# A change to a kernel

A Trainium2 kernel in raw Bass. Each change is traced through the code before it is run; then its result is given, and at the end why.

## The inputs

From the reference program:

~~~python
kernel_name = 'mk_flamingo_gated_d1_seqx_r8_3ce19a'
~~~

The reference program's inputs, by name, type and shape:

~~~text
x: float32 [64, 64, 128]
ctx_1024: float32 [64, 64, 128]
mask_Bx1xS2_if1: int32 [64, 1, 64]
g_xattn: float32 [1]
g_ffn: float32 [1]
L0_xattn_Wq: float32 [128, 128]
L0_xattn_bq: float32 [128]
L0_xattn_Wk: float32 [128, 128]
L0_xattn_bk: float32 [128]
L0_xattn_Wv: float32 [128, 128]
L0_xattn_bv: float32 [128]
L0_xattn_Wo: float32 [128, 128]
L0_xattn_bo: float32 [128]
L0_ffn_W1: float32 [8, 128, 512]
L0_ffn_b1: float32 [8, 512]
L0_ffn_W2: float32 [8, 512, 128]
L0_ffn_b2: float32 [8, 128]
L0_ffn_Wr: float32 [128, 8]
L0_ffn_br: float32 [8]
~~~

## The kernel

This version passes the check below. Parts that the changes do not touch are left out, as marked.

~~~python
import math
from contextlib import ExitStack
import numpy as np
import concourse.bass as bass
from concourse import mybir
F32 = mybir.dt.float32
F16 = mybir.dt.float16
I32 = mybir.dt.int32
ALU = mybir.AluOpType
ACT = mybir.ActivationFunctionType
AX = mybir.AxisListType
PE_ENGINE, SP_ENGINE = mybir.EngineType.PE, mybir.EngineType.SP
P = 128
B, S, D = 64, 64, 128
H, HD = 16, 8
T = B * S // P
NE, FF = 8, 512
FC = FF // P
NS = T + NE - 1
NA = 4
STK = 32
ROW_MASK = 25
MASKED = -60000.0
SCALE = 1.0 / math.sqrt(HD)
EPS = 1e-5
OUT_OF_RANGE = 8192
RING = 4
GOT = 6
W_SCALE = 64.0
QX = D + NE
ROW = 144
R_LOGIT, R_MEAN, R_VAR, R_STD, R_GATE, R_ID = 128, 136, 137, 138, 139, 140
CAP = 33 * P
SORTED = NE * CAP + P
GRP = 4
CHUNKS = ((0, 4), (4, 8), (8, 16), (16, 24), (24, 32))
GROUPS = ((0, 8), (8, 16), (16, 24), (24, 30), (30, 32))
LAST_LAG = 9
C_ID, C_COS, C_SIN, C_IOTA, C_REV, C_POW, C_EPS, NCF = 0, 128, 136, 144, 184, 192, 193, 194
K_ID, K_TRI, K_ONE, K_EXP, K_SEL, K_BASE, NCH = 0, 128, 256, 384, 1408, 2432, 2440
def constants():
    f = np.zeros((P, NCF), np.float32)
    h = np.zeros((P, NCH), np.float16)
    r = np.arange(P)
    f[:, C_ID:C_ID + P] = np.eye(P)
    half = HD // 2
    div = np.exp(np.arange(half, dtype=np.float32) * np.float32(-(math.log(10000.0) / half)))
    ang = (np.arange(S, dtype=np.float32)[:, None] * div[None, :]).astype(np.float32)
    cos, sin = np.cos(ang.astype(np.float64)), np.sin(ang.astype(np.float64))
    c = np.repeat(cos, 2, axis=1)
    s = np.stack([-sin, sin], axis=-1).reshape(S, HD)
    f[:, C_COS:C_COS + HD] = np.tile(c, (P // S, 1))
    f[:, C_SIN:C_SIN + HD] = np.tile(s, (P // S, 1))
    f[:, C_IOTA:C_IOTA + NS] = np.arange(NS)[None, :]
    f[:, C_REV:C_REV + NE] = NE - np.arange(NE)[None, :]
    f[:, C_POW] = -0.5
    f[:, C_EPS] = EPS
    h[:, K_ID:K_ID + P] = np.eye(P)
    h[:, K_TRI:K_TRI + P] = r[:, None] < r[None, :]
    h[:, K_ONE:K_ONE + P] = 1
    e = h[:, K_EXP:K_EXP + NE * P].reshape(P, NE, P)
    for i in range(NE):
        e[i, i, :] = 1
        e[32 + i, i, :] = 1
    sel = h[:, K_SEL:K_SEL + 8 * P].reshape(P, 8, P)
    for j in range(8):
        for hh in range(2):
            sel[2 * j + hh, j, S * hh:S * hh + S] = -1
    h[:, K_BASE:K_BASE + NE] = (CAP // P) * np.arange(NE)[None, :]
    ids = (P * np.arange(T)[None, :] + r[:, None]).astype(np.int32)
    return f, h, ids
def wait(eng, sem, n):
    if n > 0:
        eng.wait_ge(sem, n)
def alone(eng, passed):
    eng.sem_inc(passed, 1)
def build(nc, x, ctx_t, mask, g_x, g_f, Wq, bq, Wk, bk, Wv, bv, Wo, bo, W1, b1, W2, b2, Wr, br,
          x_t, WoN, const_f, const_h, const_i, rows, out):
    stack = ExitStack()
    with stack:
        def sb(name, shape, dt=F32):
            return stack.enter_context(nc.sbuf_tensor(name, shape, dt))
        def sem(name):
            return stack.enter_context(nc.semaphore(name))
        cf = sb("cf", [P, NCF])
# ... lines 86 to 123 left out
        br_bc = sb("br_bc", [P, NE])
# ... lines 125 to 132 left out
        x_all = sb("x_all", [P, T, ROW])
# ... lines 134 to 143 left out
        WIN = 2 * H * STK + 8
# ... lines 145 to 157 left out
        rvar2 = sb("rvar2", [P, T, 1])
        logit = sb("logit", [P, T, NE])
        lmax = sb("lmax", [P, T])
        ldif = sb("ldif", [P, T, NE])
        lexp = sb("lexp", [P, T, NE])
        lsum = sb("lsum", [P, T])
        gate = sb("gate", [P, T])
        eq = sb("eq", [P, T, NE])
        cand = sb("cand", [P, T, NE])
        cmax = sb("cmax", [P, T])
        oh = sb("oh", [P, T, NE], F16)
        ohsum = sb("ohsum", [P, len(GROUPS) + 1, NE], F16)
        ohpart = sb("ohpart", [P, len(GROUPS), NE])
        place = sb("place", [P, T, NE])
        dest = sb("dest", [P, T])
# ... lines 173 to 193 left out
        ps = [stack.enter_context(nc.psum_tensor(f"ps{i}", [P, 1024], F32)) for i in range(4)]
# ... lines 195 to 209 left out
        s_wq, s_wkv, s_wr, s_const, s_cf, s_mk, s_qb, s_kb, s_vo, s_late, s_bld, s_ids = (sem(n) for n in (
            "wq_loaded", "wkv_loaded", "wr_loaded", "const16_loaded", "const32_loaded", "mask_loaded", "query_bias_loaded",
            "key_bias_loaded", "output_weights_loaded", "late_weights_loaded", "expert_biases_loaded", "ids_loaded"))
        s_x = [sem(f"x_loaded{c}") for c in range(len(CHUNKS))]
        s_xt = [sem(f"x_transposed_loaded{c}") for c in range(len(CHUNKS))]
        s_ct = [sem(f"context_loaded{c}") for c in range(len(CHUNKS))]
        s_w1ld = [sem(f"w1_loaded{i}") for i in range(2)]
        s_w2ld, s_w1hi, s_w1lo = sem("w2_loaded"), sem("w1_hi_made"), sem("w1_lo_made")
        (s_avg, s_kz, s_z0, s_z1, s_bq, s_mn, s_mb, s_means, s_wc, s_ks, s_tg, s_prep, s_woT, s_c, s_cs, s_bh, s_idc,
         s_blank, s_warm, s_oh0, s_wow) = (sem(n) for n in (
             "averager_made", "kbd_zeroed", "biases_zeroed", "stacks_zeroed", "key_bias_split", "mask_steps", "mask_made",
             "means_made", "weights_centred", "key_weights_scaled", "gates_ready", "setup_steps", "output_weights_scaled",
             "output_bias_made", "output_bias_split", "expert_biases_split", "ids_copied", "blank_rows_made",
             "gelu_table_loaded", "count_base_ready", "output_router_scaled"))
        s_vz, s_v1, s_kz2, s_cz = sem("value_buffers_zeroed"), sem("value_ones_made"), sem("kbd_second_half_zeroed"), sem("output_bias_zeroed")
        s_wox, s_const2, s_idw, s_zb = sem("output_router_made"), sem("selectors_loaded"), sem("identity_copied"), sem("expert_biases_zeroed")
        kbd_ld = [sem(f"kbd_loaded{i}") for i in range(RING)]
        (bn_s, bn_a, rv1, rs1, qkv_done, qe_ev, lx_ev, k_ev, v_ev, rope1, rope2, rope_done, hi_done, lo_done, mrow,
         stk_done, kT_ev, qT_ev, s_done, mx_done, mxT_done, mxT_ev, st_done, p_rdy, pv_done, o_ev, oT_done, rden_done,
         on_done, onT_done, onT_ev, op_done, x2_done, bn2_s, bn2_a) = (sem(n) for n in (
             "stats", "mean_var", "var_eps", "rstd_made", "projected", "q_scaled", "router_part_copied", "k_copied", "v_copied",
             "rope_cos", "rope_sin", "rope_made", "hi_made", "lo_made", "mask_row_made", "stacks_transposed",
             "kT_copied", "qT_copied", "scores_made", "max_made", "max_transposed", "max_copied", "scoresT_made",
             "probs_made", "pv_made", "o_copied", "o_transposed", "rden_made", "o_normalised", "on_transposed", "on_copied",
             "attn_projected", "x2_made", "stats2", "mean_var2"))
        (g_var, g_std, g_step, g_dif, g_exp, g_oh, g_sum, g_rank, g_dest, g_gate, g_end, g_endi, g_off, g_te, g_read) = (
            sem(n) for n in (
                "route_var_eps", "route_rstd", "route_step", "route_differences", "route_exp", "route_onehot",
                "route_counted", "route_ranks", "route_places", "route_gates", "route_ends", "route_ends_copied",
                "tile_offsets", "tile_experts", "route_ranks_read"))
        g_sent, g_fill = sem("rows_scattered"), sem("blank_rows_stored")
        sp_passed, pool_passed, act_passed = sem("sp_passed"), sem("pool_passed"), sem("act_passed")
        f_z, f_T, f_hi, f_lo, f_h, f_gelu, f_y, f_fin = (sem(n) for n in (
            "ffn_normalised", "ffn_transposed", "ffn_hi", "ffn_lo", "ffn_hidden", "ffn_gelu", "ffn_y", "ffn_final"))
        f_got = [sem(f"ffn_loaded{i}") for i in range(GOT)]
        f_st = [sem(f"ffn_scattered{i}") for i in range(RING)]
        ct_d = ctx_t.rearrange("d (t n) -> d t n", n=P)
        xt_d = x_t.rearrange("d (t n) -> d t n", n=P)
        x_d = x.rearrange("b s d -> (b s) d").rearrange("(t p) d -> p t d", p=P)
        out_d = out.rearrange("b s d -> (b s) d")
        vec = lambda a: a.rearrange("(o n) -> o n", o=1)
        def chunk_of(t):
            return next(c for c, (a, b) in enumerate(CHUNKS) if a <= t < b)
        def heads(a, first, n):
            return a[:, first:first + n * STK].rearrange("p (h r) -> p h r", r=STK)
        def q_stack(par):
            return heads(stk[:, par, :], 0, H)
        def k_stack(par):
            return heads(stk[:, par, :], H * STK + 8, H)
        def over_h(a, n):
            return a.rearrange("p (o d) -> p o d", o=1).broadcast_to([P, n, HD])
        def pipeline(step):
            for i in range(T + LAST_LAG):
                step(i)
        def live(t):
            return 0 <= t < T
        GROUP_AT = {b - 1 + 6: g for g, (a, b) in enumerate(GROUPS)}
        STATS_AT = {i: (4 + 2 * i, 5 + 2 * i) if i < 4 else (i + 8,) for i in range(T - 8)}
        RSTD_AT = {1: 1, 3: 2, 7: 3, 11: 4, 15: 5, 19: 6, 23: 7}
        SCATTER_AT = {**{i: 1 for i in range(16, 32)}, 32: 3, 33: 3, 34: 2}
        EXPERT_AT = {4 + 3 * e: e for e in range(NE)}
        block = stack.enter_context(nc.Block())
        @block.sync
        def _(sp):
            sp.dma_start(wq_t[:, :], Wq).then_inc(s_wq, 16)
            sp.dma_start(wr_n[:, :], Wr).then_inc(s_wr, 16)
            a, b = CHUNKS[0]
            sp.dma_start(x_all[:, a:b, 0:D], x_d[:, a:b, :]).then_inc(s_x[0], 16)
            sp.dma_start(wk_t[:, :], Wk).then_inc(s_wkv, 16)
            sp.dma_start(mask_i[:, :], mask).then_inc(s_mk, 16)
# ... lines 280 to 284 left out
            a, b = CHUNKS[1]
            sp.dma_start(x_all[:, a:b, 0:D], x_d[:, a:b, :]).then_inc(s_x[1], 16)
            sp.dma_start(wo_t[:, :], Wo).then_inc(s_vo, 16)
            sp.dma_start(wo_n[:, :], WoN).then_inc(s_vo, 16)
# ... lines 289 to 291 left out
            sp.dma_start(gates[:, 1:2], vec(g_f).partition_broadcast(P)).then_inc(s_late, 16)
            sp.dma_start(br_bc[:, :], vec(br).partition_broadcast(P)).then_inc(s_late, 16)
            a, b = CHUNKS[2]
            sp.dma_start(x_all[:, a:b, 0:D], x_d[:, a:b, :]).then_inc(s_x[2], 16)
            def rows_of(c):
                a, b = CHUNKS[c]
                sp.dma_start(x_all[:, a:b, 0:D], x_d[:, a:b, :]).then_inc(s_x[c], 16)
            def columns_of(c):
                a, b = CHUNKS[c]
                sp.dma_start(xt_all[:, a:b, :], xt_d[:, a:b, :]).then_inc(s_xt[c], 16)
            def context_of(c):
                a, b = CHUNKS[c]
                sp.dma_start(ct_all[:, a:b, :], ct_d[:, a:b, :]).then_inc(s_ct[c], 16)
            def step(i):
                t = i - 1
                if live(t):
                    s, par = t % RING, t % 2
                    sp.wait_ge(kT_ev, t + 1)
                    alone(sp, sp_passed)
                    if t < RING:
                        sp.wait_ge(s_kz if t < 2 else s_kz2, 1)
                        alone(sp, sp_passed)
                    wait(sp, st_done, t - RING + 1)
                    alone(sp, sp_passed)
                    for g in range(4):
                        r = slice(STK * g, STK * g + STK)
                        sp.dma_start(kbd[r, s, g // 2, :, g % 2, :],
                                     kT[r, par, :, :].rearrange("p a (b k) -> p (a b) k", b=2)).then_inc(kbd_ld[s], 16)
                if i in (3, 9, 15):
                    columns_of(2 + (i - 3) // 6)
                if i in (5, 11, 17):
                    context_of(2 + (i - 5) // 6)
                if i in (6, 12):
                    rows_of(3 + (i - 6) // 6)
                if i == 2:
                    sp.dma_start(ids[:, :], const_i).then_inc(s_ids, 16)
                if i == 14:
                    sp.wait_ge(s_zb, 2)
                    alone(sp, sp_passed)
                    for r in (0, 32):
                        sp.dma_start(b1_f[r:r + NE, :], b1).then_inc(s_bld, 16)
                        sp.dma_start(b2_f[r:r + NE, :], b2).then_inc(s_bld, 16)
                if i in EXPERT_AT:
                    e = EXPERT_AT[i]
                    wait(sp, s_w1lo, e - 1)
                    alone(sp, sp_passed)
                    sp.dma_start(w1_f[:, e % 2, :], W1[e, :, :]).then_inc(s_w1ld[e % 2], 16)
                    sp.dma_start(w2_f[:, e, :, :], W2[e, :, :].rearrange("(c p) d -> p c d", p=P)).then_inc(s_w2ld, 16)
# ... lines 340 to 369 left out
        def _(pool):
# ... lines 371 to 374 left out
            def rstd_of(c):
                ts = slice(c * GRP, (c + 1) * GRP)
                pool.wait_ge(rv1, c + 1)
                pool.tensor_tensor(rstd[:, ts, :], rvar[:, ts, :],
                                   cf[:, C_POW:C_POW + 1].rearrange("p (o n) -> p o n", o=1).broadcast_to([P, GRP, 1]),
                                   ALU.pow).then_inc(rs1, 1)
            def rstd2_of(g):
                a, b = GROUPS[g]
                pool.wait_ge(g_var, g + 1)
                pool.tensor_tensor(x_all[:, a:b, R_STD:R_STD + 1], rvar2[:, a:b, :],
                                   cf[:, C_POW:C_POW + 1].rearrange("p (o n) -> p o n", o=1).broadcast_to([P, b - a, 1]),
                                   ALU.pow).then_inc(g_std, 1)
            rstd_of(0)
            sent = [0]
            def scatter():
                t = sent[0]
                g = next(n for n, (a, b) in enumerate(GROUPS) if a <= t < b)
                pool.wait_ge(g_dest, g + 1)
                pool.wait_ge(g_gate, g + 1)
                alone(pool, pool_passed)
                pool.indirect_dma_start(
                    out=rows, out_offset=bass.IndirectOffsetOnAxis(ap=dest_i[:, t:t + 1], axis=0),
                    in_=x_all[:, t, :], in_offset=None,
                    bounds_check=SORTED - 1, oob_is_err=False).then_inc(g_sent, 16)
                sent[0] += 1
            def step(i):
                t = i - 1
                if live(t):
                    par = t % 2
                    pool.wait_ge(hi_done, 2 * t + 2)
                    wait(pool, stk_done, t - 1)
                    f = rot[:, par, :].rearrange("p (h d) -> p h d", d=HD)
                    win = heads(stk[:, par, :], 0, 2 * H)
                    pool.tensor_tensor(win[:, :, 16:24], f, win[:, :, 8:16], ALU.subtract).then_inc(lo_done, 1)
                for _ in range(SCATTER_AT.get(i, 0)):
                    scatter()
                t = i
                if live(t):
                    par = t % 2
                    pool.wait_ge(qe_ev, t + 1)
                    pool.wait_ge(k_ev, t + 1)
                    wait(pool, hi_done, 2 * t - 2)
                    wait(pool, lo_done, t - 1)
                    f = qk[:, par, :].rearrange("p (h d) -> p h d", d=HD)
                    swapped = qk[:, par, :].rearrange("p (c two) -> p c two", two=2)[:, :, ::-1]
                    sin_p = sin_t.rearrange("p (o c two) -> p o c two", o=1, two=2).broadcast_to([P, 2 * H, HD // 2, 2])
                    pool.tensor_tensor(rot[:, par, :].rearrange("p (h d) -> p h d", d=HD), f, over_h(cos_t, 2 * H),
                                       ALU.mult).then_inc(rope1, 1)
                    pool.tensor_tensor(rot_s[:, par, :].rearrange("p (h c two) -> p h c two", c=HD // 2, two=2),
                                       qk[:, par, :].rearrange("p (h c two) -> p h c two", c=HD // 2, two=2)[:, :, :, ::-1],
                                       sin_p, ALU.mult).then_inc(rope2, 1)
                    pool.wait_ge(rope2, t + 1)
                    pool.tensor_tensor(rot[:, par, :], rot[:, par, :], rot_s[:, par, :], ALU.add).then_inc(rope_done, 1)
                if i in RSTD_AT:
                    rstd_of(RSTD_AT[i])
                if i == 4:
                    pool.memset(blank[:, :], 0.0).then_inc(s_blank, 1)
                    pool.wait_ge(s_blank, 1)
                    pool.memset(blank_i[:, R_ID:R_ID + 1], OUT_OF_RANGE).then_inc(s_blank, 1)
                    pool.memset(x_all[:, :, R_ID:ROW], 0.0).then_inc(s_idc, 1)
                if i in GROUP_AT:
                    rstd2_of(GROUP_AT[i])
# ... lines 437 to 450 left out
        def _(act):
# ... lines 452 to 454 left out
            act.dma_start(wkv[:, D:2 * D], Wv).then_inc(s_wkv, 16)
            act.dma_start(cf[:, :], const_f).then_inc(s_cf, 16)
            act.dma_start(ch[:, 0:K_EXP + P], const_h[:, 0:K_EXP + P]).then_inc(s_const, 16)
            a, b = CHUNKS[1]
# ... lines 459 to 462 left out
            def step(i):
# ... lines 464 to 475 left out
                if live(t):
                    par, s = t % 2, t % RING
                    act.wait_ge(qe_ev, t + 1)
                    act.activation(x_all[:, t, R_LOGIT:R_LOGIT + NE], ps_lx, ACT.Copy).then_inc(lx_ev, 1)
                    if t == 0:
                        act.wait_ge(s_mb, 2)
# ... lines 482 to 522 left out
                if i - 2 in GROUP_AT:
                    g = GROUP_AT[i - 2]
                    a, b = GROUPS[g]
                    act.wait_ge(g_dif, g + 1)
                    act.activation(lexp[:, a:b, :], ldif[:, a:b, :], ACT.Exp).then_inc(g_exp, 1)
            pipeline(step)
            act.activation(warm[:, :], gates[:, :], ACT.Gelu).then_inc(s_warm, 1)
            def ffn(i):
                t = i
                if t < NS:
                    act.wait_ge(f_T, t + 1)
                    wait(act, f_h, t - 1)
                    act.activation(gT[:, t % 2, 0, :], bank[t % 2][:, 0:P], ACT.Copy).then_inc(f_hi, 1)
                t = i - 1
                if 0 <= t < NS:
                    act.wait_ge(f_h, t + 1)
                    wait(act, f_y, t - 1)
                    act.activation(hT[:, t % 2, :, :].rearrange("p c n -> p (c n)"), bank[2 + t % 2], ACT.Gelu,
                                   scale=1.0 / W_SCALE).then_inc(f_gelu, 1)
# ... lines 542 to 544 left out
        def _(pe):
            pe.wait_ge(s_wq, 16)
            pe.wait_ge(s_wr, 16)
            pe.wait_ge(s_avg, 1)
            pe.matmul(bank[0][:, 0:D], avg[:, :], wq_t[:, :], start=True, stop=True)
            pe.matmul(bank[0][:, D:QX], avg[:, :], wr_n[:, :], start=True, stop=True).then_inc(s_means, 1)
            def rank_of(g):
                a, b = GROUPS[g]
                n = b - a
                pe.wait_ge(g_oh, g + 1)
                pe.wait_ge(g_sum, g + 1)
                pe.wait_ge(x2_done, min(T, b + 2))
                o = ps_rank[:, 0:n * NE].rearrange("p (t e) -> p t e", e=NE)
                pe.matmul(o, tri_h, oh[:, a:b, :], start=True, stop=False)
                for m in range(n - 1):
                    k = n - 1 - m
                    pe.matmul(o[:, m + 1:n, :], ones_h,
                              oh[:, a + m:a + m + 1, :].broadcast_to([P, k, NE]), start=False, stop=False)
                mm = pe.matmul(o, ones_h, ohsum[:, g:g + 1, :].broadcast_to([P, n, NE]), start=False, stop=True)
                if g == len(GROUPS) - 1:
                    mm = pe.matmul(ps_end, ones_h, ohsum[:, g + 1, :], start=True, stop=True)
                mm.then_inc(g_rank, 1)
            def step(i):
# ... lines 568 to 602 left out
                    pe.wait_ge(v_ev, t * 4 + 4)
                    wait(pe, on_done, t)
                    for b in range(2):
                        for j in range(8):
                            r = 32 * (j % 4)
                            c = (j // 4) * P + b * S
                            mm = pe.matmul(ps_o[r:r + 32, c:c + S], vx[:, s, b, j, :], pr[:, par, j, b, :],
                                           start=True, stop=True)
                    mm.then_inc(pv_done, 1)
                if i - 2 in GROUP_AT:
                    rank_of(GROUP_AT[i - 2])
                t = i - 5
                if live(t):
                    if t == 0:
                        pe.wait_ge(s_cs, 2)
                    pe.wait_ge(on_done, t + 1)
                    wait(pe, x2_done, t)
                    if i - 2 in GROUP_AT:
                        pe.wait_ge(g_read, GROUP_AT[i - 2] + 1)
                    pe.transpose(ps_onT, on[:, t % 2, :], ident).then_inc(onT_done, 1)
                t = i - 2
                if live(t):
                    s = t % RING
                    pe.wait_ge(kbd_ld[s], (t // RING) * 64 + 64)
                    pe.wait_ge(qT_ev, t + 1)
                    wait(pe, mx_done, t)
                    for a in range(NA):
                        for b in range(2):
# ... lines 631 to 664 left out
                if live(t):
                    pe.wait_ge(mx_done, t + 1)
                    pe.wait_ge(qT_ev, min(T, t + 2))
                    wait(pe, mxT_ev, t)
                    pe.transpose(ps_mx, mx[:, t % 2, :], ident_h).then_inc(mxT_done, 1)
# ... lines 670 to 680 left out
            def ffn(i):
                if i % 8 == 0 and i < NS:
                    n = min(8, NS - i)
                    regs = nc.values_load_multi_w_load_instructions(
                        te_i[0:1, i:i + n], engines=[PE_ENGINE], min_val=0, max_val=NE - 1,
                        skip_runtime_bounds_check_because="the number of an expert is a sum of seven comparisons, so 0 to 7")[1]
                    experts.update({i + m: r for m, r in enumerate(regs)})
                t = i
                if t < NS:
                    pe.wait_ge(f_z, t + 1)
                    wait(pe, f_lo, t - 1)
                    pe.transpose(bank[t % 2][:, 0:P], z[:, t % 2, :], ident).then_inc(f_T, 1)
                t = i - 1
                if 0 <= t < NS:
                    e, par = experts[t], t % 2
                    pe.wait_ge(f_lo, t + 1)
                    wait(pe, f_gelu, t - 1)
                    for c in range(FC):
                        o = bank[2 + par][:, P * c:P * c + P]
                        w_h = w1_h[:, bass.ds(e, 1), P * c:P * c + P].rearrange("p o n -> p (o n)")
                        w_l = w1_l[:, bass.ds(e, 1), P * c:P * c + P].rearrange("p o n -> p (o n)")
                        one = exp_h[:, bass.ds(e, 1), :].rearrange("p o n -> p (o n)")
                        pe.matmul(o, b1_h[:, P * c:P * c + P], one, start=True, stop=False)
                        pe.matmul(o, w_h, gT[:, par, 0, :], start=False, stop=False)
                        pe.matmul(o, w_h, gT[:, par, 1, :], start=False, stop=False)
                        mm = pe.matmul(o, w_l, gT[:, par, 0, :], start=False, stop=True)
                    mm.then_inc(f_h, 1)
                t = i - 2
                if 0 <= t < NS:
                    e, par = experts.pop(t), t % 2
                    pe.wait_ge(f_gelu, t + 1)
                    wait(pe, f_fin, t - 1)
                    o = bank[4 + par][:, 0:D]
                    one = exp_h[:, bass.ds(e, 1), :].rearrange("p o n -> p (o n)")
                    pe.matmul(o, one, b2_h[:, :], start=True, stop=False)
                    for c in range(FC):
                        mm = pe.matmul(o, hT[:, par, c, :], w2_f[:, bass.ds(e, 1), c, :].rearrange("p o n -> p (o n)"),
                                       start=False, stop=(c == FC - 1))
                    mm.then_inc(f_y, 1)
# ... lines 720 to 722 left out
        def _(dve):
# ... lines 724 to 732 left out
            def stats_of(t):
                if t == CHUNKS[chunk_of(t)][0]:
                    dve.wait_ge(s_x[chunk_of(t)], 16)
                dve.bn_stats(st6[:, t % 2, :], x_all[:, t, 0:D]).then_inc(bn_s, 1)
                dve.wait_ge(bn_s, t + 1)
                dve.bn_aggr(mv[:, t, :], st6[:, t % 2, :]).then_inc(bn_a, 1)
                if t % GRP == GRP - 1:
                    dve.wait_ge(bn_a, t + 1)
                    ts = slice(t + 1 - GRP, t + 1)
                    dve.tensor_scalar(rvar[:, ts, :], mv[:, ts, 1:2], EPS, None, ALU.add).then_inc(rv1, 1)
            for t in range(GRP):
                stats_of(t)
# ... lines 745 to 752 left out
            up, low = slice(0, 64), slice(32, 64)
            dve.tensor_scalar(bk_h[up, :], bk_f[up, :], W_SCALE, None, ALU.mult).then_inc(s_bq, 1)
            dve.wait_ge(s_bq, 1)
            dve.scalar_tensor_tensor(out=bk_h[low, :], in0=bk_f[low, :], scalar=W_SCALE, in1=bk_h[low, :],
                                     op0=ALU.mult, op1=ALU.subtract).then_inc(s_bq, 1)
            dve.wait_ge(s_mk, 16)
            dve.tensor_copy(mask_f[:, :], mask_i[:, :]).then_inc(s_mn, 1)
            dve.wait_ge(s_mn, 1)
            dve.tensor_scalar(mask_f[:, :], mask_f[:, :], 0.0, None, ALU.not_equal).then_inc(s_mn, 1)
            dve.wait_ge(s_mn, 2)
            dve.tensor_scalar(mask_b[:, :], mask_f[:, :], 1.0, -MASKED, ALU.subtract, ALU.mult).then_inc(s_mb, 1)
            dve.tensor_scalar(mask_s[:, :], mask_f[:, :], 1.0 / W_SCALE, None, ALU.mult).then_inc(s_mb, 1)
            def output_bias():
                dve.wait_ge(s_cf, 16)
                dve.wait_ge(s_vo, 64)
                dve.tensor_copy(id_wr[:, 0:P], ident).then_inc(s_idw, 1)
                dve.tensor_tensor(c_tmp[:, :], wo_n[:, :], bv_bc[:, :], ALU.mult).then_inc(s_prep, 1)
                dve.wait_ge(s_prep, 1)
                dve.tensor_reduce(c_col[:, 0:1], c_tmp[:, :], AX.X, ALU.add).then_inc(s_prep, 1)
                dve.wait_ge(s_prep, 2)
                dve.tensor_scalar(c_col[:, 1:2], c_col[:, 0:1], bo_col[:, :], None, ALU.add).then_inc(s_prep, 1)
                dve.wait_ge(s_prep, 3)
                dve.wait_ge(s_tg, 1)
                dve.tensor_scalar(c_col[:, 2:3], c_col[:, 1:2], tg[:, 0:1], None, ALU.mult).then_inc(s_prep, 1)
                dve.wait_ge(s_prep, 4)
                dve.tensor_scalar(c_bc[:, :], ones_h, c_col[:, 2:3], None, ALU.mult).then_inc(s_prep, 1)
                dve.tensor_scalar(wo_x[:, 0:D], wo_t[:, :], tg[:, 0:1], None, ALU.mult).then_inc(s_wow, 1)
                dve.wait_ge(s_wox, 1)
                dve.tensor_scalar(wo_x[:, D:QX], bank[4][:, 0:NE], tg[:, 0:1], None, ALU.mult).then_inc(s_wow, 1)
            def output_bias_halves():
                dve.wait_ge(s_c, 1)
                dve.wait_ge(s_cz, 1)
                dve.tensor_copy(c_h[up, :], bank[4][up, P:P + QX]).then_inc(s_cs, 1)
                dve.wait_ge(s_cs, 1)
                dve.tensor_tensor(c_h[low, :], bank[4][low, P:P + QX], c_h[low, :], ALU.subtract).then_inc(s_cs, 1)
            def expert_biases():
                dve.wait_ge(s_bld, 64)
                dve.tensor_scalar(b1_h[:, :], b1_f[:, :], W_SCALE, None, ALU.mult).then_inc(s_bh, 1)
                dve.tensor_copy(b2_h[:, :], b2_f[:, :]).then_inc(s_bh, 1)
                dve.wait_ge(s_bh, 2)
                lo = slice(32, 32 + NE)
                dve.scalar_tensor_tensor(out=b1_h[lo, :], in0=b1_f[lo, :], scalar=W_SCALE, in1=b1_h[lo, :],
                                         op0=ALU.mult, op1=ALU.subtract).then_inc(s_bh, 1)
                dve.tensor_tensor(b2_h[lo, :], b2_f[lo, :], b2_h[lo, :], ALU.subtract).then_inc(s_bh, 1)
            steps = [0]
            def then(ins):
                steps[0] += 1
                ins.then_inc(g_step, 1)
                dve.wait_ge(g_step, steps[0])
            def over_e(a, n):
                return a.rearrange("p (t o) -> p t o", o=1).broadcast_to([P, n, NE])
            def over_t(a, n):
                return a.rearrange("p (o e) -> p o e", o=1).broadcast_to([P, n, NE])
            def route_var(g):
                a, b = GROUPS[g]
                dve.wait_ge(bn2_a, b)
                dve.tensor_scalar(rvar2[:, a:b, :], x_all[:, a:b, R_VAR:R_VAR + 1], EPS, None, ALU.add).then_inc(g_var, 1)
            def route_onehot(g):
                a, b = GROUPS[g]
                n = b - a
                ts = slice(a, b)
                if g == 0:
                    dve.wait_ge(s_late, 48)
                    dve.wait_ge(s_cf, 16)
                dve.wait_ge(g_std, g + 1)
                then(dve.tensor_tensor(logit[:, ts, :], x_all[:, ts, R_LOGIT:R_LOGIT + NE],
                                       x_all[:, ts, R_STD:R_STD + 1].broadcast_to([P, n, NE]), ALU.mult))
                then(dve.tensor_tensor(logit[:, ts, :], logit[:, ts, :], over_t(br_bc[:, :], n), ALU.add))
                then(dve.tensor_reduce(lmax[:, ts], logit[:, ts, :], AX.X, ALU.max))
                dve.tensor_tensor(ldif[:, ts, :], logit[:, ts, :], over_e(lmax[:, ts], n), ALU.subtract).then_inc(g_dif, 1)
                then(dve.tensor_tensor(eq[:, ts, :], logit[:, ts, :], over_e(lmax[:, ts], n), ALU.is_equal))
                then(dve.tensor_tensor(cand[:, ts, :], eq[:, ts, :], over_t(cf[:, C_REV:C_REV + NE], n), ALU.mult))
                then(dve.tensor_reduce(cmax[:, ts], cand[:, ts, :], AX.X, ALU.max))
                dve.tensor_tensor(oh[:, ts, :], cand[:, ts, :], over_e(cmax[:, ts], n), ALU.is_equal).then_inc(g_oh, 1)
                dve.wait_ge(g_oh, g + 1)
                then(dve.tensor_reduce(ohpart[:, g, :], oh[:, ts, :].rearrange("p t e -> p e t"), AX.X, ALU.add))
                dve.tensor_tensor(ohsum[:, g + 1, :], ohsum[:, g, :], ohpart[:, g, :], ALU.add).then_inc(g_sum, 1)
            def route_places(g):
                a, b = GROUPS[g]
                n = b - a
                ts = slice(a, b)
                dve.wait_ge(g_rank, g + 1)
                dve.tensor_tensor(place[:, ts, :], ps_rank[:, 0:n * NE].rearrange("p (t e) -> p t e", e=NE),
                                  oh[:, ts, :], ALU.mult).then_inc(g_read, 1)
                dve.wait_ge(g_read, g + 1)
                then(dve.tensor_reduce(dest[:, ts], place[:, ts, :], AX.X, ALU.add))
                dve.tensor_copy(dest_i[:, ts], dest[:, ts]).then_inc(g_dest, 1)
                if g == len(GROUPS) - 1:
                    dve.tensor_copy(end_i[:, :], ps_end).then_inc(g_endi, 1)
                    then(dve.tensor_copy(end_f[:, :], ps_end))
            def route_gates(g):
                a, b = GROUPS[g]
                ts = slice(a, b)
                dve.wait_ge(g_exp, g + 1)
                then(dve.tensor_reduce(lsum[:, ts], lexp[:, ts, :], AX.X, ALU.add))
                then(dve.reciprocal(gate[:, ts], lsum[:, ts]))
                dve.tensor_scalar(x_all[:, ts, R_GATE], gate[:, ts], tg[:, 1:2], None, ALU.mult).then_inc(g_gate, 1)
            def tile_tables():
                then(dve.scalar_tensor_tensor(out=n_f[:, :], in0=base_h, scalar=-float(P), in1=end_f[:, :],
                                              op0=ALU.mult, op1=ALU.add))
                then(dve.tensor_scalar(n_f[:, :], n_f[:, :], float(P - 1), None, ALU.add))
                then(dve.tensor_copy(n_i[:, 0, :], n_f[:, :]))
                then(dve.tensor_scalar(n_i[:, 1, :], n_i[:, 0, :], 7, None, ALU.arith_shift_right))
                then(dve.tensor_copy(base[:, 0, 5:4 + NE], n_i[:, 1, 0:NE - 1]))
                then(dve.tensor_scalar(jump[:, 0:NE - 1], base[:, 0, 5:4 + NE], -float(P), float(CAP), ALU.mult, ALU.add))
                for n in range(3):
                    d = 1 << n
                    p, q = base[:, n % 2, :], base[:, 1 - n % 2, :]
                    then(dve.tensor_tensor(q[:, 4:4 + NE], p[:, 4:4 + NE], p[:, 4 - d:4 - d + NE], ALU.add))
                def og(a):
                    return a.rearrange("p (o n) -> p o n", o=1).broadcast_to([1, NS, NE - 1])
                then(dve.tensor_tensor(te_c[:, :, :],
                                       cf[0:1, C_IOTA:C_IOTA + NS].rearrange("p (n o) -> p n o", o=1).broadcast_to([1, NS, NE - 1]),
                                       og(base[0:1, 1, 5:4 + NE]), ALU.is_ge))
                then(dve.tensor_tensor(off_c[:, :, :], te_c[:, :, :], og(jump[0:1, 0:NE - 1]), ALU.mult))
                then(dve.tensor_reduce(off_f[:, 0, :], off_c[:, :, :], AX.X, ALU.add))
                then(dve.scalar_tensor_tensor(out=off_f[:, 1, :], in0=cf[0:1, C_IOTA:C_IOTA + NS], scalar=float(P),
                                              in1=off_f[:, 0, :], op0=ALU.mult, op1=ALU.add))
                then(dve.tensor_scalar(off_f[:, 2, :], off_f[:, 1, :], end_f[0:1, NE - 1:NE], None, ALU.min))
                dve.tensor_copy(off_i[:, :], off_f[:, 2, :]).then_inc(g_off, 1)
                then(dve.tensor_reduce(te_f[:, :], te_c[:, :, :], AX.X, ALU.add))
                dve.tensor_copy(te_i[:, :], te_f[:, :]).then_inc(g_te, 1)
            def step(i):
                t = i - 5
                if live(t):
                    dve.wait_ge(oT_done, t + 1)
                    wait(dve, on_done, t - 1)
                    o_ps = ps_oT.rearrange("p (h c) -> p h c", c=16)
                    dve.reciprocal(rden[:, t % 2, :], o_ps[:, :, HD]).then_inc(rden_done, 1)
                    dve.wait_ge(rden_done, t + 1)
                    wait(dve, onT_done, t - 1)
                    dve.tensor_tensor(on[:, t % 2, :].rearrange("p (h d) -> p h d", d=HD), o_ps[:, :, 0:HD],
                                      rden[:, t % 2, :].rearrange("p (h o) -> p h o", o=1).broadcast_to([P, H, HD]),
                                      ALU.mult).then_inc(on_done, 1)
                if i - 3 in EXPERT_AT:
                    e = EXPERT_AT[i - 3]
                    dve.wait_ge(s_w1hi, e + 1)
                    dve.scalar_tensor_tensor(out=w1_l[:, e, :], in0=w1_f[:, e % 2, :], scalar=W_SCALE,
                                             in1=w1_h[:, e, :], op0=ALU.mult, op1=ALU.subtract).then_inc(s_w1lo, 1)
                t = i
                if live(t):
                    if t == 0:
                        dve.wait_ge(s_qb, 16)
                    dve.wait_ge(rs1, t // GRP + 1)
                    dve.wait_ge(qkv_done, t + 1)
                    wait(dve, rope2, t - 1)
                    dve.scalar_tensor_tensor(out=qk[:, t % 2, 0:D], in0=ps_q, scalar=rstd[:, t, :], in1=bq_bc[:, :],
                                             op0=ALU.mult, op1=ALU.add).then_inc(qe_ev, 1)
                t = i - 6
                if live(t):
                    dve.wait_ge(op_done, t + 1)
                    dve.wait_ge(lx_ev, t + 1)
                    dve.tensor_tensor(x_all[:, t, 0:QX], ps_op, x_all[:, t, 0:QX], ALU.add).then_inc(x2_done, 1)
                if i - 2 in GROUP_AT:
                    route_places(GROUP_AT[i - 2])
                t = i - 1
                if live(t):
                    dve.wait_ge(stk_done, t + 1)
                    if t >= 2:
                        dve.wait_ge(kbd_ld[(t - 2) % RING], ((t - 2) // RING + 1) * 64)
                    dve.tensor_copy(kT[:, t % 2, :, :].rearrange("p a n -> p (a n)"), ps_stk[:, NA * P:2 * NA * P]
                                    ).then_inc(kT_ev, 1)
                for t in STATS_AT.get(i, ()):
                    stats_of(t)
                t = i - 2
                if live(t):
                    dve.wait_ge(s_done, t + 1)
                    wait(dve, mxT_done, t - 1)
                    dve.tensor_reduce(mx[:, t % 2, 0:H], ps_s[:, :].rearrange("p (h k) -> p h k", k=S), AX.X, ALU.max
                                      ).then_inc(mx_done, 1)
                t = i
                if live(t):
                    par = t % 2
                    dve.wait_ge(rope_done, t + 1)
                    wait(dve, stk_done, t - 1)
                    win = heads(stk[:, par, :], 0, 2 * H)
                    f = rot[:, par, :].rearrange("p (h d) -> p h d", d=HD)
                    q_f, k_f = (f[:, w * H:w * H + H, :].rearrange("p h (o d) -> p h o d", o=1).broadcast_to([P, H, 2, HD])
                                for w in range(2))
                    dve.tensor_copy(win[:, 0:H, 0:16].rearrange("p h (c d) -> p h c d", c=2), q_f).then_inc(hi_done, 1)
# ... lines 933 to 935 left out
                if live(t):
                    dve.wait_ge(x2_done, t + 1)
                    dve.bn_stats(st6b[:, t % 2, :], x_all[:, t, 0:D]).then_inc(bn2_s, 1)
                    dve.wait_ge(bn2_s, t + 1)
                    dve.bn_aggr(x_all[:, t, R_MEAN:R_MEAN + 2], st6b[:, t % 2, :]).then_inc(bn2_a, 1)
                if i == 3:
                    dve.memset(c_h[:, :], 0.0).then_inc(s_cz, 1)
# ... lines 943 to 949 left out
                if i == 8:
                    dve.wait_ge(s_ids, 16)
                    dve.wait_ge(s_idc, 1)
                    dve.tensor_copy(x_int[:, :, R_ID], ids[:, :]).then_inc(s_idc, 1)
                    dve.wait_ge(s_const2, 16)
                    dve.tensor_copy(ohsum[:, 0, :], base_h).then_inc(s_oh0, 1)
                    dve.memset(base[:, :, :], 0.0).then_inc(s_oh0, 1)
                if i in GROUP_AT:
                    route_var(GROUP_AT[i])
                if i - 1 in GROUP_AT:
                    route_onehot(GROUP_AT[i - 1])
                if i - 2 in GROUP_AT:
                    route_gates(GROUP_AT[i - 2])
            pipeline(step)
            tile_tables()
            def ffn(i):
                t = i
                if t < NS:
                    s = t % GOT
                    dve.wait_ge(f_got[s], 16 * (t // GOT + 1))
                    wait(dve, f_T, t - 1)
                    dve.tensor_scalar(z[:, t % 2, :], got[:, s, 0:D], got[:, s, R_MEAN:R_MEAN + 1],
                                      got[:, s, R_STD:R_STD + 1], ALU.subtract, ALU.mult).then_inc(f_z, 1)
                t = i - 1
                if 0 <= t < NS:
                    dve.wait_ge(f_hi, t + 1)
                    wait(dve, f_h, t - 1)
                    dve.tensor_tensor(gT[:, t % 2, 1, :], bank[t % 2][:, 0:P], gT[:, t % 2, 0, :], ALU.subtract
                                      ).then_inc(f_lo, 1)
                t = i - 3
                if 0 <= t < NS:
                    s = t % RING
                    dve.wait_ge(f_y, t + 1)
                    wait(dve, f_st[s], 16 * (t // RING))
                    dve.scalar_tensor_tensor(out=fin[:, s, :], in0=bank[4 + t % 2][:, 0:D],
                                             scalar=got[:, t % GOT, R_GATE:R_GATE + 1], in1=got[:, t % GOT, 0:D],
                                             op0=ALU.mult, op1=ALU.add).then_inc(f_fin, 1)
            for i in range(NS + 3):
                ffn(i)
_INS = ['x', 'ctx_1024', 'mask_Bx1xS2_if1', 'g_xattn', 'g_ffn', 'L0_xattn_Wq', 'L0_xattn_bq', 'L0_xattn_Wk',
        'L0_xattn_bk', 'L0_xattn_Wv', 'L0_xattn_bv', 'L0_xattn_Wo', 'L0_xattn_bo', 'L0_ffn_W1', 'L0_ffn_b1',
        'L0_ffn_W2', 'L0_ffn_b2', 'L0_ffn_Wr', 'L0_ffn_br']
def kernel(**inputs):
# ... lines 993 to 1003 left out
    for name in _INS + ["x_t", "WoN"] + list(tables):
        a = np.ascontiguousarray(laid[name] if name in laid else inputs[name])
        arrays[f"in_{name}"] = a
        args.append(nc.dram_tensor(f"in_{name}", a.shape, mybir.dt.from_np(a.dtype), kind="ExternalInput").ap())
    rows = nc.dram_tensor("rows", (SORTED, ROW), F32, kind="Internal").ap()
    out = nc.dram_tensor("out_0", (B, S, D), F32, kind="ExternalOutput").ap()
# ... lines 1010 to 1013 left out
~~~

## The check

Each version is built for the chip and then run in the instruction-level simulator with its race detector on. The run must end, and the outputs must be finite and agree with the reference within bounds. A version can fail by a data race, a semaphore race, a deadlock, NaN or inf, wrong values, a read of memory that it has not written, or a refusal by the build. The simulator fills memory that was never written with NaN and refuses most reads of bytes that still belong to an earlier tile.

## Change 1, to the kernel above

~~~diff
--- before.py
+++ after.py
@@ -35,7 +35,7 @@
 GRP = 4
 CHUNKS = ((0, 4), (4, 8), (8, 16), (16, 24), (24, 32))
 GROUPS = ((0, 8), (8, 16), (16, 24), (24, 30), (30, 32))
-LAST_LAG = 9
+LAST_LAG = 10
 C_ID, C_COS, C_SIN, C_IOTA, C_REV, C_POW, C_EPS, NCF = 0, 128, 136, 144, 184, 192, 193, 194
 K_ID, K_TRI, K_ONE, K_EXP, K_SEL, K_BASE, NCH = 0, 128, 256, 384, 1408, 2432, 2440
 def constants():
@@ -237,6 +237,9 @@
                 "route_var_eps", "route_rstd", "route_step", "route_differences", "route_exp", "route_onehot",
                 "route_counted", "route_ranks", "route_places", "route_gates", "route_ends", "route_ends_copied",
                 "tile_offsets", "tile_experts", "route_ranks_read"))
+        (r_scaled, r_logit, r_max, r_cand, r_first, r_part, r_dest, r_sum, r_recip) = (sem(n) for n in (
+            "route_scaled", "route_logits", "route_max", "route_candidates", "route_first", "route_part", "route_dest",
+            "route_exp_sum", "route_exp_reciprocal"))
         g_sent, g_fill = sem("rows_scattered"), sem("blank_rows_stored")
         sp_passed, pool_passed, act_passed = sem("sp_passed"), sem("pool_passed"), sem("act_passed")
         f_z, f_T, f_hi, f_lo, f_h, f_gelu, f_y, f_fin = (sem(n) for n in (
@@ -553,7 +556,7 @@
                 n = b - a
                 pe.wait_ge(g_oh, g + 1)
                 pe.wait_ge(g_sum, g + 1)
-                pe.wait_ge(x2_done, min(T, b + 2))
+                pe.wait_ge(x2_done, min(T, b + 3))
                 o = ps_rank[:, 0:n * NE].rearrange("p (t e) -> p t e", e=NE)
                 pe.matmul(o, tri_h, oh[:, a:b, :], start=True, stop=False)
                 for m in range(n - 1):
@@ -609,16 +612,16 @@
                             mm = pe.matmul(ps_o[r:r + 32, c:c + S], vx[:, s, b, j, :], pr[:, par, j, b, :],
                                            start=True, stop=True)
                     mm.then_inc(pv_done, 1)
-                if i - 2 in GROUP_AT:
-                    rank_of(GROUP_AT[i - 2])
+                if i - 3 in GROUP_AT:
+                    rank_of(GROUP_AT[i - 3])
                 t = i - 5
                 if live(t):
                     if t == 0:
                         pe.wait_ge(s_cs, 2)
                     pe.wait_ge(on_done, t + 1)
                     wait(pe, x2_done, t)
-                    if i - 2 in GROUP_AT:
-                        pe.wait_ge(g_read, GROUP_AT[i - 2] + 1)
+                    if i - 3 in GROUP_AT:
+                        pe.wait_ge(g_read, GROUP_AT[i - 3] + 1)
                     pe.transpose(ps_onT, on[:, t % 2, :], ident).then_inc(onT_done, 1)
                 t = i - 2
                 if live(t):
@@ -803,49 +806,83 @@
                 return a.rearrange("p (t o) -> p t o", o=1).broadcast_to([P, n, NE])
             def over_t(a, n):
                 return a.rearrange("p (o e) -> p o e", o=1).broadcast_to([P, n, NE])
+            def group(g):
+                a, b = GROUPS[g]
+                return slice(a, b), b - a
             def route_var(g):
-                a, b = GROUPS[g]
-                dve.wait_ge(bn2_a, b)
-                dve.tensor_scalar(rvar2[:, a:b, :], x_all[:, a:b, R_VAR:R_VAR + 1], EPS, None, ALU.add).then_inc(g_var, 1)
-            def route_onehot(g):
-                a, b = GROUPS[g]
-                n = b - a
-                ts = slice(a, b)
+                ts, n = group(g)
+                dve.wait_ge(bn2_a, GROUPS[g][1])
+                dve.tensor_scalar(rvar2[:, ts, :], x_all[:, ts, R_VAR:R_VAR + 1], EPS, None, ALU.add).then_inc(g_var, 1)
+            def route_scaled(g):
+                ts, n = group(g)
+                dve.wait_ge(g_std, g + 1)
+                dve.tensor_tensor(logit[:, ts, :], x_all[:, ts, R_LOGIT:R_LOGIT + NE],
+                                  x_all[:, ts, R_STD:R_STD + 1].broadcast_to([P, n, NE]), ALU.mult).then_inc(r_scaled, 1)
+            def route_logits(g):
+                ts, n = group(g)
                 if g == 0:
                     dve.wait_ge(s_late, 48)
                     dve.wait_ge(s_cf, 16)
-                dve.wait_ge(g_std, g + 1)
-                then(dve.tensor_tensor(logit[:, ts, :], x_all[:, ts, R_LOGIT:R_LOGIT + NE],
-                                       x_all[:, ts, R_STD:R_STD + 1].broadcast_to([P, n, NE]), ALU.mult))
-                then(dve.tensor_tensor(logit[:, ts, :], logit[:, ts, :], over_t(br_bc[:, :], n), ALU.add))
-                then(dve.tensor_reduce(lmax[:, ts], logit[:, ts, :], AX.X, ALU.max))
+                dve.wait_ge(r_scaled, g + 1)
+                dve.tensor_tensor(logit[:, ts, :], logit[:, ts, :], over_t(br_bc[:, :], n), ALU.add).then_inc(r_logit, 1)
+            def route_max(g):
+                ts, n = group(g)
+                dve.wait_ge(r_logit, g + 1)
+                dve.tensor_reduce(lmax[:, ts], logit[:, ts, :], AX.X, ALU.max).then_inc(r_max, 1)
+            def route_dif(g):
+                ts, n = group(g)
+                dve.wait_ge(r_max, g + 1)
                 dve.tensor_tensor(ldif[:, ts, :], logit[:, ts, :], over_e(lmax[:, ts], n), ALU.subtract).then_inc(g_dif, 1)
-                then(dve.tensor_tensor(eq[:, ts, :], logit[:, ts, :], over_e(lmax[:, ts], n), ALU.is_equal))
-                then(dve.tensor_tensor(cand[:, ts, :], eq[:, ts, :], over_t(cf[:, C_REV:C_REV + NE], n), ALU.mult))
-                then(dve.tensor_reduce(cmax[:, ts], cand[:, ts, :], AX.X, ALU.max))
+            def route_cand(g):
+                ts, n = group(g)
+                dve.wait_ge(g_dif, g + 1)
+                dve.scalar_tensor_tensor(out=cand[:, ts, :], in0=ldif[:, ts, :], scalar=0.0,
+                                         in1=over_t(cf[:, C_REV:C_REV + NE], n), op0=ALU.is_ge, op1=ALU.mult
+                                         ).then_inc(r_cand, 1)
+            def route_first(g):
+                ts, n = group(g)
+                dve.wait_ge(r_cand, g + 1)
+                dve.tensor_reduce(cmax[:, ts], cand[:, ts, :], AX.X, ALU.max).then_inc(r_first, 1)
+            def route_onehot(g):
+                ts, n = group(g)
+                dve.wait_ge(r_first, g + 1)
                 dve.tensor_tensor(oh[:, ts, :], cand[:, ts, :], over_e(cmax[:, ts], n), ALU.is_equal).then_inc(g_oh, 1)
+            def route_part(g):
+                ts, n = group(g)
                 dve.wait_ge(g_oh, g + 1)
-                then(dve.tensor_reduce(ohpart[:, g, :], oh[:, ts, :].rearrange("p t e -> p e t"), AX.X, ALU.add))
+                dve.tensor_reduce(ohpart[:, g, :], oh[:, ts, :].rearrange("p t e -> p e t"), AX.X, ALU.add
+                                  ).then_inc(r_part, 1)
+            def route_count(g):
+                dve.wait_ge(r_part, g + 1)
+                wait(dve, g_sum, g)
                 dve.tensor_tensor(ohsum[:, g + 1, :], ohsum[:, g, :], ohpart[:, g, :], ALU.add).then_inc(g_sum, 1)
-            def route_places(g):
-                a, b = GROUPS[g]
-                n = b - a
-                ts = slice(a, b)
+            def route_place(g):
+                ts, n = group(g)
                 dve.wait_ge(g_rank, g + 1)
                 dve.tensor_tensor(place[:, ts, :], ps_rank[:, 0:n * NE].rearrange("p (t e) -> p t e", e=NE),
                                   oh[:, ts, :], ALU.mult).then_inc(g_read, 1)
+            def route_dest(g):
+                ts, n = group(g)
                 dve.wait_ge(g_read, g + 1)
-                then(dve.tensor_reduce(dest[:, ts], place[:, ts, :], AX.X, ALU.add))
+                dve.tensor_reduce(dest[:, ts], place[:, ts, :], AX.X, ALU.add).then_inc(r_dest, 1)
+            def route_index(g):
+                ts, n = group(g)
+                dve.wait_ge(r_dest, g + 1)
                 dve.tensor_copy(dest_i[:, ts], dest[:, ts]).then_inc(g_dest, 1)
                 if g == len(GROUPS) - 1:
                     dve.tensor_copy(end_i[:, :], ps_end).then_inc(g_endi, 1)
                     then(dve.tensor_copy(end_f[:, :], ps_end))
+            def route_sum(g):
+                ts, n = group(g)
+                dve.wait_ge(g_exp, g + 1)
+                dve.tensor_reduce(lsum[:, ts], lexp[:, ts, :], AX.X, ALU.add).then_inc(r_sum, 1)
+            def route_recip(g):
+                ts, n = group(g)
+                dve.wait_ge(r_sum, g + 1)
+                dve.reciprocal(gate[:, ts], lsum[:, ts]).then_inc(r_recip, 1)
             def route_gates(g):
-                a, b = GROUPS[g]
-                ts = slice(a, b)
-                dve.wait_ge(g_exp, g + 1)
-                then(dve.tensor_reduce(lsum[:, ts], lexp[:, ts, :], AX.X, ALU.add))
-                then(dve.reciprocal(gate[:, ts], lsum[:, ts]))
+                ts, n = group(g)
+                dve.wait_ge(r_recip, g + 1)
                 dve.tensor_scalar(x_all[:, ts, R_GATE], gate[:, ts], tg[:, 1:2], None, ALU.mult).then_inc(g_gate, 1)
             def tile_tables():
                 then(dve.scalar_tensor_tensor(out=n_f[:, :], in0=base_h, scalar=-float(P), in1=end_f[:, :],
@@ -873,6 +910,7 @@
                 then(dve.tensor_reduce(te_f[:, :], te_c[:, :, :], AX.X, ALU.add))
                 dve.tensor_copy(te_i[:, :], te_f[:, :]).then_inc(g_te, 1)
             def step(i):
+                before, after, third = (GROUP_AT.get(i - n) for n in (1, 2, 3))
                 t = i - 5
                 if live(t):
                     dve.wait_ge(oT_done, t + 1)
@@ -884,6 +922,10 @@
                     dve.tensor_tensor(on[:, t % 2, :].rearrange("p (h d) -> p h d", d=HD), o_ps[:, :, 0:HD],
                                       rden[:, t % 2, :].rearrange("p (h o) -> p h o", o=1).broadcast_to([P, H, HD]),
                                       ALU.mult).then_inc(on_done, 1)
+                if after is not None:
+                    route_dif(after)
+                if third is not None:
+                    route_sum(third)
                 if i - 3 in EXPERT_AT:
                     e = EXPERT_AT[i - 3]
                     dve.wait_ge(s_w1hi, e + 1)
@@ -903,8 +945,10 @@
                     dve.wait_ge(op_done, t + 1)
                     dve.wait_ge(lx_ev, t + 1)
                     dve.tensor_tensor(x_all[:, t, 0:QX], ps_op, x_all[:, t, 0:QX], ALU.add).then_inc(x2_done, 1)
-                if i - 2 in GROUP_AT:
-                    route_places(GROUP_AT[i - 2])
+                if after is not None:
+                    route_cand(after)
+                if third is not None:
+                    route_place(third)
                 t = i - 1
                 if live(t):
                     dve.wait_ge(stk_done, t + 1)
@@ -912,14 +956,32 @@
                         dve.wait_ge(kbd_ld[(t - 2) % RING], ((t - 2) // RING + 1) * 64)
                     dve.tensor_copy(kT[:, t % 2, :, :].rearrange("p a n -> p (a n)"), ps_stk[:, NA * P:2 * NA * P]
                                     ).then_inc(kT_ev, 1)
+                if before is not None:
+                    route_scaled(before)
+                if after is not None:
+                    route_first(after)
+                if third is not None:
+                    route_dest(third)
                 for t in STATS_AT.get(i, ()):
                     stats_of(t)
+                if before is not None:
+                    route_logits(before)
+                if after is not None:
+                    route_onehot(after)
+                if third is not None:
+                    route_index(third)
                 t = i - 2
                 if live(t):
                     dve.wait_ge(s_done, t + 1)
                     wait(dve, mxT_done, t - 1)
                     dve.tensor_reduce(mx[:, t % 2, 0:H], ps_s[:, :].rearrange("p (h k) -> p h k", k=S), AX.X, ALU.max
                                       ).then_inc(mx_done, 1)
+                if before is not None:
+                    route_max(before)
+                if after is not None:
+                    route_part(after)
+                if third is not None:
+                    route_recip(third)
                 t = i
                 if live(t):
                     par = t % 2
@@ -956,10 +1018,10 @@
                     dve.memset(base[:, :, :], 0.0).then_inc(s_oh0, 1)
                 if i in GROUP_AT:
                     route_var(GROUP_AT[i])
-                if i - 1 in GROUP_AT:
-                    route_onehot(GROUP_AT[i - 1])
-                if i - 2 in GROUP_AT:
-                    route_gates(GROUP_AT[i - 2])
+                if after is not None:
+                    route_count(after)
+                if third is not None:
+                    route_gates(third)
             pipeline(step)
             tile_tables()
             def ffn(i):
~~~

### Trace

**1. The hunks in diff order.**
- `LAST_LAG` 9→10: `pipeline` runs i = 0..41.
- Nine new semaphores: `r_scaled` to `r_recip`.
- PE `rank_of`: `x2_done` bound b+2→b+3. It touches `ps_rank`, `ps_end`.
- PE `step`: `rank_of` and the `g_read` wait move from i-2 to i-3.
- DVE `route_*`: three functions split into many; `then` (`g_step`) becomes per-stage semaphores; `eq` is dropped and `cand` comes from `ldif`.
- DVE `step`: `before`, `after`, `third` = groups at i-1, i-2, i-3, with stages spread between the pipeline stages. `route_count` and `route_gates` come at the end.
- No hunk touches Pool (`SCATTER_AT`, `scatter`) or Activation (`Exp` at i-2).

**2. Trip numbers.** `GROUP_AT = {b - 1 + 6: g ...}` gives 13→0, 21→1, 29→2, 35→3, 37→4. The last `third` is at i = 40, inside 0..41. Group 0 runs `route_var` at 13, `before` at 14, `after` at 15 and `third` at 16. Before the change, `route_places(0)` and `route_gates(0)` ran at i = 15. So `g_dest` and `g_gate` for group 0 now arrive one DVE step later.

**3. New operands.** `route_cand` computes (`ldif` >= 0) * `C_REV`. `ldif` is logit minus lmax, so it is 0 at the maximum and negative elsewhere; the comparison gives the same flags as `is_equal` did. The operands are SBUF float32 over all 128 partitions. `cf` is covered by `s_cf` 16, which `route_logits(0)` waits on first in DVE order. The expression is legal and its values are equal.

**4. Chain within one group.** Is each read ordered after its producer on the same engine? The Trainium skill says the drain does not make a same-engine read-after-write safe and that a semaphore does.
- `route_logits` waits `r_scaled`, `route_max` waits `r_logit`, `route_dif` waits `r_max`.
- `route_cand` waits `g_dif`, `route_first` waits `r_cand`, `route_onehot` waits `r_first`.
- `route_part` waits `g_oh`; `route_count` waits `r_part` and, by `wait(dve, g_sum, g)`, the earlier sum.
- `route_dest` waits `g_read`, `route_index` waits `r_dest`.
- `route_recip` waits `r_sum`, `route_gates` waits `r_recip`.

Each of these semaphores rises by one per group on one engine, so value g+1 has one meaning. `ohsum[:, 0, :]` was made at i = 8; `s_oh0` is not waited on in `route_count(0)` in the printed lines. The copy is followed by many DVE instructions and waits on later ones before i = 15, and those lines did not change. Nothing here is newly exposed.

**5. PE against DVE at i = 16.** PE's `rank_of(0)` waits `g_oh` 1 and `g_sum` 1 (DVE step 15) and `x2_done` 11. DVE increments `x2_done` to 11 at t = i-6 = 10 in step 16, printed before `route_place(third)`. Does PE wait on something DVE gives only after `route_place`? Its `g_read` wait for 1 comes after `rank_of(0)` has raised `g_rank`, and `route_place` needs only `g_rank` 1. The pair closes. The last group's min(32, 35) = 32 also closes. Part of PE `step` is left out, but both sides moved by one trip together, which keeps this ordering.

**6. Activation at i = 15.** `if i - 2 in GROUP_AT` selects group 0; it waits `g_dif` 1, which DVE step 15 now issues early (`route_dif(after)`). `g_exp` 1 then follows for `route_sum` in DVE step 16. The direction is sound.

**7. Pool against DVE at i = 16.** Pool did not move, while the DVE stages did. Does the first scatter still get its counts in time?

Pool step 16, in order:
- t = 15: `pool.wait_ge(hi_done, 2 * t + 2)` = 32, then the subtract that makes `lo_done` 16.
- `for _ in range(SCATTER_AT.get(i, 0)): scatter()`: `SCATTER_AT[16]` is 1, `sent[0]` = 0, so g = 0. It executes `pool.wait_ge(g_dest, g + 1)` and `pool.wait_ge(g_gate, g + 1)`, both for 1.
- Only afterwards, t = 16: the cos product, the sin product and the add that ends in `.then_inc(rope_done, 1)`, which makes `rope_done` 17.

DVE step 16, in order:
- the t = 11 normalise, `route_sum(0)`, `w1_l` of expert 3, `qe_ev` 17, x2 of tile 10, `route_place(0)`, kT of tile 15, `route_dest(0)`, stats, `route_index(0)`, which raises `g_dest` to 1.
- the max of tile 14, then `route_recip(0)`.
- `t = i`, live(16): `dve.wait_ge(rope_done, t + 1)`, that is 17.
- the stack copies, bn_stats, and at the very end `route_gates(third)`, which raises `g_gate` to 1.

**8. Can anything break that loop?** `g_gate` is incremented only in `route_gates`, and no earlier group exists, so it is 0 until the end of DVE step 16. `rope_done` is incremented once per tile by Pool; after Pool step 15 it stands at 16. Pool therefore waits for `g_gate` 1 ahead of making `rope_done` 17, and DVE waits for `rope_done` 17 ahead of making `g_gate` 1. Each engine has one in-order instruction stream, so neither can go past its wait to later work. In the original, `g_gate` 1 came at the end of DVE step 15, which needs only `rope_done` 16 from Pool step 15, so no such loop existed.

**9. Left-out lines.** Pool and DVE have some omitted lines, but the ones deciding here, the scatter loop, the rope block, the `rope_done` wait and the `route_gates` call, are printed in full. The later groups repeat the risk in weaker form: tile 8's scatter at i = 24 coincides with group 1's `third` step (21 + 3 = 24), and tile 16's at i = 32 with group 2's `third` step, where no tile 32 is live and the rope block is skipped. The first hit is at 16 in any case.

**10. Weighing.** The routing arithmetic, the stage semaphores and the PE shift hold. The unmoved scatter schedule makes a two-engine cycle at i = 16 between `g_gate` and `rope_done`. It depends on no timing, so it is expected on every schedule, and no race was found that would come ahead of it. The forecast is that the run stops with Pool and DVE waiting on each other.

Verdict before the run: it deadlocks (chance of passing: 3 in 100).

### Result

The version deadlocked.

~~~text
DeadlockException: Deadlock detected!
simulate(): machine quiescent with 8 timeline(s) still parked — deadlock:
  Core 0: DVE waits for PL, PL waits for DVE.
  Core 0: DVE is stuck at I-9561 (EventSemaphore, just before kernel.py:994): rope_made (Sem176) is 16 and must be >= 17. PL I-1065 (TensorTensor, kernel.py:430) would add 1, but comes 7 instructions after I-1054, where PL is stuck; 15 more instructions would add to it.
  Core 0: PL is stuck at I-1054 (EventSemaphore, just before kernel.py:398): route_gates (Sem209) is 0 and must be >= 1. DVE I-9569 (TensorScalarPtr, kernel.py:886) would add 1, but comes 5 instructions after I-9561, where DVE is stuck; 4 more instructions would add to it.
  Core 0: PE is stuck at I-3994 (EventSemaphore, just before kernel.py:600): hi_made (Sem177) is 32 and must be >= 34. DVE I-9562 (TensorCopy, kernel.py:994) would add 1, but comes 1 instruction after I-9561, where DVE is stuck; 31 more instructions would add to it.
  Core 0: ACT is stuck at I-2035 (Activation, kernel.py:482): q_scaled (Sem170) is 17 and must be >= 18. DVE I-9579 (TensorScalarPtr, kernel.py:941) would add 1, but comes 11 instructions after I-9561, where DVE is stuck; 14 more instructions would add to it.
  Core 0: SP is stuck at I-236 (EventSemaphore, just before kernel.py:321): kT_copied (Sem181) is 16 and must be >= 17. DVE I-9585 (TensorCopy, kernel.py:957) would add 1, but comes 15 instructions after I-9561, where DVE is stuck; 15 more instructions would add to it.
~~~

## Trying a fix

Step 7 found this: PL's stuck wait is route_gates 0 against 1, DVE's is rope_made 16 against 17, the other three engines queue behind. SCATTER_AT must begin each group one step later, at 17, 25 and 33; shifting the whole table keeps 24 scatters.

~~~diff
--- before.py
+++ after.py
@@ -270,5 +270,5 @@
         STATS_AT = {i: (4 + 2 * i, 5 + 2 * i) if i < 4 else (i + 8,) for i in range(T - 8)}
         RSTD_AT = {1: 1, 3: 2, 7: 3, 11: 4, 15: 5, 19: 6, 23: 7}
-        SCATTER_AT = {**{i: 1 for i in range(16, 32)}, 32: 3, 33: 3, 34: 2}
+        SCATTER_AT = {**{i: 1 for i in range(17, 33)}, 33: 3, 34: 3, 35: 2}
         EXPERT_AT = {4 + 3 * e: e for e in range(NE)}
         block = stack.enter_context(nc.Block())
~~~

Pool makes rope_done 17 in step 16 before its first scatter, so DVE can finish step 16 and raise g_gate. Tiles 8 and 16 now scatter at 25 and 33, after group gates at DVE steps 24 and 32. The count stays 24, so the left-out tail likely still sends eight. The remaining risk is a hidden race in the respaced routing stages or a left-out line tied to old steps; the printed waits order them. Chance of passing: 88 in 100.

The patched version passed the check.

The run confirms that the shifted `SCATTER_AT` cures the deadlock, though the patched version was not run on a chip. "must begin each group one step later, at 17, 25 and 33" is too strong for 33: in step 32 no tile 32 is live, so no rope block stands behind the scatter. The forecast's eight scatters in the tail are a guess at left-out lines. The patch gives up the scatters' earlier place: all 24 come one Pool step later.

## Why change 1 failed

The deciding rule, from code and message, is that an engine's later instruction cannot supply what its earlier wait needs, directly or through another engine. In the passing kernel `route_gates` ended the DVE step before the first scatter's Pool step, which kept the lines safe. The cycle depends on no timing, and the Trainium skill's page on debugging hangs lists unsatisfiable semaphore waits as a cause, so a chip would hang too (not run).

The trace in hindsight. The trace's forecast was right. Steps 7 and 8 decided it, and the message confirms their values.

Step 9 is false in "repeat the risk in weaker form" for i = 24. Tile 8 waits there for `g_gate` 2, given only at the end of DVE step 24 after a wait for `rope_done` 25, which Pool makes after that scatter, so the cycle is as complete as at 16. At i = 32 the step is right, since no tile 32 is live.

Step 4's closing of `ohsum[:, 0, :]`, with no printed wait on `s_oh0`, rests on intervening waits and left-out lines. Step 5 leans on left-out PE lines. The pass of the patched version settles both for the simulator only.

To carry over. When a change moves the stage that raises a semaphore to a later place in its engine's order, check every consumer schedule on other engines, such as a table of trip numbers, for a wait on it placed ahead of work that the producer's engine needs before it reaches that stage.
